# A change to a kernel

A Trainium2 kernel in raw Bass. Each change is traced through the code before it is run; then its result is given, and at the end why.

## The inputs

From the reference program:

~~~python
kernel_name = 'mk_adj_ffn_d1_adj_r2_8a59fe'
~~~

The reference program's inputs, by name, type and shape:

~~~text
x: float32 [8, 2048, 128]
adj: float32 [2048, 2048]
L0_gnn_W: float32 [128, 128]
L0_ffn_router_w: float32 [8, 128]
L0_ffn_w1: float32 [8, 128, 128]
L0_ffn_b1: float32 [8, 128]
L0_ffn_w2: float32 [8, 128, 128]
L0_ffn_b2: float32 [8, 128]
~~~

## The kernel

This version passes the check below. Parts that the changes do not touch are left out, as marked.

~~~python
import concourse.bass as bass
from concourse import mybir
from contextlib import ExitStack
FP32 = mybir.dt.float32
FP32R = mybir.dt.float32r
ALU = mybir.AluOpType
ACT = mybir.ActivationFunctionType
AX = mybir.AxisListType
P = 128
class Plan:
    pass
def wait(eng, semaphore, n):
    if not isinstance(n, int) or n > 0:
        eng.wait_ge(semaphore, n)
def block(m, k):
    return 16 * k + m if k < 8 else 16 * m + k - 120
def gnn_moe_kernel(nc, x, adj, gnn_w, router_w, w1, b1, w2, b2, out):
    B, N, D = x.shape
    E = router_w.shape[0]
    MB = N // P
    CW = 512
    Q = CW // P
    U = 2 * MB
    v = Plan()
    v.x, v.adj, v.gnn_w, v.router_w, v.w1, v.b1, v.w2, v.b2, v.out = x, adj, gnn_w, router_w, w1, b1, w2, b2, out
    v.B, v.N, v.D, v.E, v.MB, v.CW, v.Q, v.U = B, N, D, E, MB, CW, Q, U
# ... lines 27 to 35 left out
    with ctx:
        limit = nc.sbuf_usable_end
        cursor = [nc.sbuf_base]
        def sb(name, shape, dt, at=None):
            c = cursor if at is None else at
            size = 4
            for n in shape[1:]:
                size *= n
            c[0] = (c[0] + 63) // 64 * 64
            t = nc.alloc_sbuf_tensor_at(name, shape, dt, offset=c[0])
            c[0] += size
            return t
        def sem(name):
            return ctx.enter_context(nc.semaphore(name))
        v.banks = [ctx.enter_context(nc.psum_tensor(f"bank{i}", [P, 512], FP32)) for i in range(8)]
# ... lines 51 to 66 left out
        y0_at = cursor[0]
# ... lines 68 to 79 left out
        for i, start in enumerate((y0_at, misc, stage_at[1])):
            at = [start]
            v.low[i] = sb(f"low{i}", [P, N], FP32, at)
            v.up[i] = sb(f"up{i}", [P, MB - 1, P], FP32, at)
            ends[i] = at[0]
        assert ends[0] <= y0_at + (MB // 2) * CW * 4 and ends[2] <= stage_at[1] + 2 * N * 4
        setup_at = [ends[1]]
        v.col_sum = sb("col_sum", [P, MB, P], FP32, setup_at)
        v.deg_low = sb("deg_low", [P, MB, Q], FP32, setup_at)
        v.deg_row = sb("deg_row", [P, MB], FP32, setup_at)
        v.deg_raw = sb("deg_raw", [P, MB], FP32, setup_at)
        v.deg_none = sb("deg_none", [P, MB], FP32, setup_at)
        v.deg_safe = sb("deg_safe", [P, MB], FP32, setup_at)
        at = [setup_at[0]]
# ... lines 94 to 99 stand in the diff
        v.x_var = sb("x_var", [P, U, Q], FP32, at)
        v.x_rstd = sb("x_rstd", [P, U, Q], FP32, at)
        v.y_scale = sb("y_scale", [P, MB, Q], FP32, at)
        assert at[0] <= limit, at
        late = at[0]
        at = [misc]
        v.x_res = sb("x_res", [P, Q, P], FP32, at)
        v.x1 = sb("x1", [P, Q, P], FP32, at)
        v.z = sb("z", [P, Q, P], FP32, at)
        v.res = sb("res", [P, Q, P], FP32, at)
        v.router = sb("router", [P, 5, P], FP32R, at)
        v.z_hl = sb("z_hl", [P, 2, CW], FP32R, at)
        v.stats = sb("stats", [P, Q, 6], FP32, at)
# ... lines 113 to 140 left out
        at = [y0_at]
# ... lines 142 to 162 left out
        assert at[0] <= y0_at, at
        setup, graph, experts = setup_stage(nc, sem, v), graph_stage(nc, sem, v), expert_stage(nc, sem, v)
        with nc.Block() as block_:
# ... lines 166 to 176 left out
            def _(pe):
                setup.tensor(pe)
                graph.tensor(pe)
                experts.tensor(pe)
            @block_.scalar
            def _(act):
                setup.scalar(act)
                graph.scalar(act)
                experts.scalar(act)
            @block_.vector
            def _(dve):
                setup.vector(dve)
                graph.vector(dve)
# ... lines 190 to 198 stand in the diff
    x_var_done = sem("x_var_done")
    x_rstd_done = sem("x_rstd_done")
    y_scale_done = sem("y_scale_done")
    pr.xt_turned = xt_turned = sem("xt_turned")
    pr.xt_copied = xt_copied = sem("xt_copied")
    hw_done = sem("hw_done")
    pr.hw_kept = hw_kept = sem("hw_kept")
    hw_scaled = sem("hw_scaled")
    KEPT_RAW = pr.KEPT_RAW = 4
    y1_made = sem("y1_made")
    y1_hi_done = sem("y1_hi_done")
# ... lines 210 to 222 stand in the diff
    def average_w(pe):
        pe.matmul(ps_p[1][:, 0:P], v.mean_of[:, :], v.gnn_w_sb[:, :], start=True, stop=True).then_inc(w_mean_done, 1)
    def centre_w(dve):
        dve.wait_ge(w_mean_done, 1)
        dve.tensor_tensor(out=v.gnn_w_sb[:, :], in0=v.gnn_w_sb[:, :], in1=ps_p[1][:, 0:P],
                          op=ALU.subtract).then_inc(w_centred, 1)
    def statistics(dve, k):
        raw = v.x_raw[slot(k)]
        dve.wait_ge(x_in[slot(k)], loads_until(k))
        for q in range(Q):
            dve.bn_stats(out=v.x_stats[:, q, :], in_=raw[:, q, :])
        dve.drain()
        for q in range(Q):
            last = dve.bn_aggr(out=v.x_mv[:, q, 0:2], in_=v.x_stats[:, q, :])
        last.then_inc(x_mv_done, 1)
        dve.wait_ge(x_mv_done, k + 1)
        dve.tensor_reduce(out=v.x_var[:, k, :], in_=v.x_mv[:, :, 1:3], axis=AX.X, op=ALU.add).then_inc(x_var_done, 1)
    def invert(pool, ks):
        a, b = ks[0], ks[-1] + 1
        pool.wait_ge(x_var_done, b)
        pool.tensor_tensor(out=v.x_rstd[:, a:b, :].rearrange("p k q -> p (k q)"),
                           in0=v.x_var[:, a:b, :].rearrange("p k q -> p (k q)"), in1=v.neg_half[:, 0:Q * (b - a)],
                           op=ALU.pow).then_inc(x_rstd_done, b - a)
    def scale_kept(pool, k):
        _, m = place(k)
        pool.wait_ge(x_rstd_done, k + 1)
        pool.wait_ge(hw_kept, k + 1)
# ... lines 250 to 252 left out
    def wait_scaled(eng, k):
        eng.wait_ge(hw_scaled, min(k + 1, KEPT_RAW))
        if k >= KEPT_RAW:
            eng.wait_ge(hw_kept, k + 1)
# ... lines 257 to 259 left out
        pool.tensor_scalar(v.y_scale[:, m, :], v.x_rstd[:, k, :], v.d_inv[:, m:m + 1], None,
                           ALU.mult).then_inc(y_scale_done, 1)
    def turn_x(pe, k):
        pe.wait_ge(x_in[slot(k)], loads_until(k))
        wait(pe, xt_copied, k)
        for q in range(Q):
            last = pe.transpose(ps_x[:, q * P:(q + 1) * P], v.x_raw[slot(k)][:, q, :], v.ident[:, :])
        last.then_inc(xt_turned, 1)
    def copy_x(act, k):
        act.wait_ge(xt_turned, k + 1)
        wait(act, hw_done, k - 1)
        act.activation(v.x_t[k % 2][:, :], ps_x[:, :], ACT.Copy).then_inc(xt_copied, 1)
    def project(pe, k):
# ... lines 273 to 282 stand in the diff
            last = pe.matmul(ps_p[k][:, q * P:(q + 1) * P], v.x_t[k % 2][:, q * P:(q + 1) * P], v.gnn_w_sb[:, :],
                             start=True, stop=True)
        last.then_inc(hw_done, 1)
    def keep(act, k):
        _, m = place(k)
        act.wait_ge(hw_done, k + 1)
        if k < KEPT_RAW:
            act.activation(v.hw0[:, m, :], ps_p[k][:, :], ACT.Copy).then_inc(hw_kept, 1)
        else:
            act.wait_ge(x_rstd_done, k + 1)
            for q in range(Q):
                last = act.activation(v.hw0[:, m, q * P:(q + 1) * P], ps_p[k][:, q * P:(q + 1) * P], ACT.Identity,
                                      scale=v.x_rstd[:, k, q:q + 1])
            last.then_inc(hw_kept, 1)
    def scale(dve, k):
# ... lines 298 to 304 left out
        dve.tensor_tensor(out=v.y1_whole[m][:, :].rearrange("p (q f) -> p q f", f=P),
                          in0=ps_p[k][:, :].rearrange("p (q f) -> p q f", f=P),
# ... lines 307 to 316 left out
    pr.load, pr.average_w, pr.centre_w, pr.statistics, pr.invert = load, average_w, centre_w, statistics, invert
    pr.scale_kept, pr.scale_by_d, pr.turn_x, pr.copy_x, pr.project = scale_kept, scale_by_d, turn_x, copy_x, project
    pr.keep, pr.scale, pr.high, pr.low, pr.wait_scaled = keep, scale, high, low, wait_scaled
    return pr
def stage_program(nc, sem, v):
    MB, Q = v.MB, v.Q
    ps_t = [v.banks[2], v.banks[3]]
    st = Plan()
    diag_done = sem("diag_done")
    st.s_turned = s_turned = sem("s_turned")
    st.hi_made = hi_made = sem("hi_made")
    st.lo_made = lo_made = sem("lo_made")
    st.acc_done = sem("acc_done")
    st.stage_out = [sem(f"stage_out{i}") for i in range(2)]
    def column(u):
        return MB - 1 - u
    def n_groups(u):
        return (column(u) + Q - 1) // Q
    def blocks(u, g):
        i = n_groups(u) - 1 - g
# ... lines 337 to 343 stand in the diff
            return FIRST.index((u, g)) + 1
        return st.ops_before[u] + (1 if g is None else 2 + g)
    def turn_index(u, g):
        return turned_first.index((u, g)) if u < 2 else st.groups_before[u] + g
    part_turned = turned_first + [(u, g) for u in range(2, MB) for g in range(n_groups(u))]
    st.ops_until = [max(ops_with(u, g) for g in [None] + list(range(n_groups(u)))) for u in range(MB)]
    def ops_for(u, m):
        return ops_with(u, None if m >= column(u) else n_groups(u) - 1 - m // Q)
    st.ops_for = ops_for
    def direct(u):
        n = column(u)
        if n < 8:
            return v.s_tri[:, 17 * n:16 * n + 16, :]
        return v.s_tri[:, 17 * n - 120:16 * 15 + n - 120 + 1:16, :]
    def diagonal(dve, u):
        n = column(u)
        dve.wait_ge(v.deg_step, v.deg_steps_until(n))
        b = block(n, n)
        dve.scalar_tensor_tensor(out=v.s_tri[:, b, :], in0=v.ident[:, :], scalar=v.deg_neg[:, n:n + 1],
                                 in1=v.s_tri[:, b, :], op0=ALU.mult, op1=ALU.add).then_inc(diag_done, 1)
    def high_direct(act, u):
        n = column(u)
        act.wait_ge(diag_done, u + 1)
        if u == 1:
            act.wait_ge(v.summed, v.all_groups)
        wait(act, st.acc_done, u - 1)
        wait(act, st.stage_out[u % 2], 16 * (u // 2))
        act.activation(v.stage[u % 2][:, 0, n:MB, :], direct(u), ACT.Copy).then_inc(hi_made, 1)
    def low_direct(dve, u):
        n = column(u)
        dve.wait_ge(hi_made, ops_with(u, None))
        dve.tensor_tensor(out=v.stage[u % 2][:, 1, n:MB, :], in0=direct(u),
                          in1=v.stage[u % 2][:, 0, n:MB, :].bitcast(FP32), op=ALU.subtract).then_inc(lo_made, 1)
    def turn_group(pe, u, g):
        n, G = column(u), turn_index(u, g)
        a, b = blocks(u, g)
        if G >= 2:
            pe.wait_ge(lo_made, ops_with(*part_turned[G - 2]))
        for m in range(a, b):
            i = m - a
            last = pe.transpose(ps_t[G % 2][:, i * P:(i + 1) * P], v.s_tri[:, block(n, m), :], v.ident[:, :])
        last.then_inc(s_turned, 1)
    def high_group(act, u, g):
        G = turn_index(u, g)
        a, b = blocks(u, g)
        act.wait_ge(s_turned, G + 1)
        act.activation(v.stage[u % 2][:, 0, a:b, :].rearrange("p m f -> p (m f)"), ps_t[G % 2][:, 0:(b - a) * P],
                       ACT.Copy).then_inc(hi_made, 1)
    def low_group(dve, u, g):
        G = turn_index(u, g)
        a, b = blocks(u, g)
        dve.wait_ge(hi_made, ops_with(u, g))
        dve.tensor_tensor(out=v.stage[u % 2][:, 1, a:b, :].rearrange("p m f -> p (m f)"),
                          in0=ps_t[G % 2][:, 0:(b - a) * P],
                          in1=v.stage[u % 2][:, 0, a:b, :].rearrange("p m f -> p (m f)").bitcast(FP32),
                          op=ALU.subtract).then_inc(lo_made, 1)
    st.n_groups, st.diagonal, st.high_direct, st.low_direct = n_groups, diagonal, high_direct, low_direct
    st.turn_group, st.high_group, st.low_group = turn_group, high_group, low_group
    return st
def setup_stage(nc, sem, v):
    E, MB, CW, Q, N = v.E, v.MB, v.CW, v.Q, v.N
# ... lines 405 to 409 left out
    summed = v.summed = sem("summed")
    relued = v.relued = sem("relued")
    col_added = sem("col_added")
    col_done = sem("col_done")
    zeroed = sem("zeroed")
    deg_step = v.deg_step = sem("deg_step")
    d_ready = v.d_ready = sem("d_ready")
    d_out_made = v.d_out_made = sem("d_out_made")
    y_hi_done = sem("y_hi_done")
    y_lo_done = v.y_lo_done = sem("y_lo_done")
    small_in = v.small_in = sem("small_in")
    v.small_loads = 3
    ROWS = list(range(MB - 1, -1, -1))
    SET = [r % 3 if r < 8 else 3 + (r - 8) % 6 for r in range(MB)]
    HALVES = [(2, 0), (2, 1), (0, 0), (0, 1), (1, 0), (1, 1)]
    FREED_BY = [None, None, None, 0, 1, 2, 3, 4, 5, 5, 6, 6, 7, 7, 8, 9]
    low = low + [v.low[i][:, h * N // 2:(h + 1) * N // 2] for i, h in HALVES]
# ... lines 427 to 446 stand in the diff
        return [a <= n < b for a, b in PARTS].index(True)
    v.deg_steps_until = lambda n: STEPS * part_of(n) + STEPS
    pr = v.pr = project_program(nc, sem, v)
    st = v.st = stage_program(nc, sem, v)
    def jobs(r):
        return range(job_first[r], job_first[r + 1]) if 0 <= r < MB else range(0)
    def row_part(j, a, b):
        if a < 8:
            return s_tri[:, 16 * a + j:16 * (b - 1) + j + 1:16, :]
        return s_tri[:, 16 * j + a - 120:16 * j + b - 120, :]
    def sync(sp):
        for r, j in enumerate(ROWS):
            s = SET[r]
            for k in jobs(r):
                pr.load(sp, k)
            if r >= 3:
                sp.wait_ge(summed, first_group[FREED_BY[r] + 1])
            sp.dma_start(low[s][:, 0:(j + 1) * P], v.adj[j * P:(j + 1) * P, 0:(j + 1) * P]).then_inc(low_in[s], 16)
# ... lines 465 to 470 stand in the diff
        pool.memset(v.mean_of[:, :], 1.0 / P).then_inc(consts_made, 1)
        pool.memset(v.neg_half[:, :], -0.5).then_inc(consts_made, 1)
        pool.memset(v.col_sum[:, MB - 1, :], 0.0).then_inc(consts_made, 1)
        for e in range(E):
            pool.memset(v.rev_iota[:, :, e:e + 1], float(E - e)).then_inc(consts_made, 1)
        pool.wait_ge(consts_made, 5 + E)
        pool.affine_select(out=ident[:, :], in_=ident[:, :], compare_op=ALU.not_equal, fill=1.0,
                           base=0, pattern=[[-1, P]], channel_multiplier=1).then_inc(consts_made, 1)
        def add_columns(j):
            pool.wait_ge(relued, until_row(j))
            wait(pool, col_added, 14 - j)
            for a, b in ((0, min(j, 8)), (8, j)):
                if b > a:
                    into = v.col_sum[:, a:b, :]
                    held = row_part(MB - 1, a, b) if j == MB - 2 else into
                    last = pool.tensor_tensor(out=into, in0=held, in1=row_part(j, a, b), op=ALU.add)
            last.then_inc(col_added, 1)
        def root(p):
            a, b = PARTS[p]
            pool.wait_ge(deg_step, STEPS * p + 4)
            pool.tensor_tensor(out=v.d_inv[:, a:b], in0=v.deg_safe[:, a:b], in1=v.neg_half[:, a:b],
                               op=ALU.pow).then_inc(d_ready, 1)
        for r, j in enumerate(ROWS):
            if r < 4:
                pr.invert(pool, jobs(r))
            for k in jobs(r - 1):
                if k < pr.KEPT_RAW:
                    pr.scale_kept(pool, k)
            if r >= 4 and jobs(r):
# ... lines 500 to 508 stand in the diff
            act.dma_start(v.rwt_sb[:, :], v.router_w.rearrange("e d -> d e")).then_inc(small_in, 16)
            act.dma_start(v.b1_sb[:, :], v.b1.rearrange("e h -> h e")).then_inc(small_in, 16)
        def relu(r, j, g):
            n = first_group[r] + g
            act.wait_ge(summed, n + 1)
            row = row_part(j, Q * g, min(Q * g + Q, j + 1))
            act.activation(row, row, ACT.Relu, accum_out=v.deg_low[:, j, g:g + 1]).then_inc(relued, 1)
        def y_high(m):
            act.wait_ge(d_ready, part_of(m) + 1)
            pr.wait_scaled(act, MB - 1 - m)
            if m < 8:
                act.wait_ge(summed, first_group[12])
# ... lines 521 to 551 stand in the diff
            n = first_group[r] + g
            s = SET[r]
            if g == 0:
                same = [i for i in range(r + 1) if SET[i] == s]
                pe.wait_ge(low_in[s], 16 * len(same))
                if j:
                    pe.wait_ge(up_in[s], 16 * len([i for i in same if ROWS[i]]))
            if n >= 36:
                pe.wait_ge(summed, n - 1)
            elif n >= 3:
                pe.wait_ge(summed, n - 2)
            for k in range(Q * g, min(Q * g + Q, j + 1)):
                src = up[s][:, k, :] if k < j else low[s][:, j * P:(j + 1) * P]
                i = k - Q * g
                last = pe.transpose(ps_a(n)[:, i * P:(i + 1) * P], src, ident[:, :])
            last.then_inc(turned, 1)
        def column_sum(k):
            if k == MB - 2:
                column = s_tri[:, block(MB - 1, k), :]
                pe.wait_ge(relued, until_row(MB - 1))
            else:
                column = v.col_sum[:, k, :]
                wait(pe, col_added, min(14 - k, 14))
# ... lines 575 to 596 stand in the diff
        dve.wait_ge(zeroed, 2)
        def add(r, j, g):
            n = first_group[r] + g
            s = SET[r]
            dve.wait_ge(turned, n + 1)
            a, b = Q * g, min(Q * g + Q, j + 1)
            dve.tensor_tensor(out=row_part(j, a, b),
                              in0=ps_a(n)[:, 0:(b - a) * P].rearrange("p (a f) -> p a f", f=P),
                              in1=low[s][:, a * P:b * P].rearrange("p (a f) -> p a f", f=P),
                              op=ALU.add).then_inc(summed, 1)
        def add_columns(j):
            dve.wait_ge(relued, until_row(j))
            dve.wait_ge(col_added, 14 - j)
            into = v.col_sum[:, 0:j, :]
            dve.tensor_tensor(out=into, in0=into, in1=row_part(j, 0, j), op=ALU.add).then_inc(col_added, 1)
        def degrees(p):
            a, b = PARTS[p]
            first = STEPS * p
            dve.wait_ge(relued, until_row(a))
            dve.tensor_reduce(out=v.deg_row[:, a:b], in_=v.deg_low[:, a:b, :], axis=AX.X, op=ALU.add).then_inc(deg_step, 1)
            dve.wait_ge(deg_step, first + 1)
            dve.wait_ge(col_done, MB - a)
            dve.tensor_tensor(out=v.deg_raw[:, a:b], in0=ps_d[p][:, a:b], in1=v.deg_row[:, a:b], op=ALU.add).then_inc(deg_step, 1)
            dve.wait_ge(deg_step, first + 2)
            dve.tensor_scalar(v.deg_none[:, a:b], v.deg_raw[:, a:b], 0.0, None, ALU.is_le).then_inc(deg_step, 1)
            dve.wait_ge(deg_step, first + 3)
            dve.scalar_tensor_tensor(out=v.deg_safe[:, a:b], in0=v.deg_raw[:, a:b], scalar=0.5, in1=v.deg_none[:, a:b],
                                     op0=ALU.mult, op1=ALU.add).then_inc(deg_step, 1)
            dve.wait_ge(deg_step, first + 4)
            dve.tensor_scalar(v.deg_neg[:, a:b], v.deg_safe[:, a:b], -2.0, None, ALU.mult).then_inc(deg_step, 1)
        def outward():
            dve.wait_ge(d_ready, len(PARTS))
            dve.tensor_scalar(v.d_out[:, :], v.d_inv[:, :], -0.5, None, ALU.mult).then_inc(d_out_made, 1)
        def y_low(m):
            dve.wait_ge(y_hi_done, MB - m)
            dve.scalar_tensor_tensor(out=v.y0_lo[:, m, :], in0=v.hw0[:, m, :], scalar=v.d_inv[:, m:m + 1],
# ... lines 633 to 668 stand in the diff
def graph_stage(nc, sem, v):
    B, E, MB, CW, Q, U, T = v.B, v.E, v.MB, v.CW, v.Q, v.U, v.T
    ident, pr, st = v.ident, v.pr, v.st
    acc = [v.banks[0], v.banks[1]]
    ps_z, ps_r = v.banks[6], v.banks[7]
    acc_done = st.acc_done
    stage_in = [sem(f"stage_in{i}") for i in range(2)]
    evicted = sem("evicted")
    x_res_in = sem("x_res_in")
    x1_done = sem("x1_done")
    mv_done = sem("mv_done")
    var_done = sem("var_done")
    rstd_done = sem("rstd_done")
# ... lines 682 to 714 left out
    def jobs(u):
        return [MB + 2 * (u - 8), MB + 2 * (u - 8) + 1] if 8 <= u < MB else []
# ... lines 717 to 725 left out
    def landed(eng, sems, u):
        if u > MB:
            eng.wait_ge(sems[1], 16 * (u - MB))
        elif u > 0:
            eng.wait_ge(sems[0], 16 * u)
    def sync(sp):
# ... lines 732 to 741 left out
        def load_x(u):
            wait(sp, x1_done, u)
# ... lines 744 to 751 left out
        sp.wait_ge(v.summed, v.all_groups)
        for u in range(U):
# ... lines 754 to 758 left out
            for k in jobs(u + 1):
                pr.load(sp, k)
# ... lines 761 to 773 left out
    def tensor(pe):
        def turn_z(u):
            pe.wait_ge(z_done, u + 1)
            wait(pe, z_lo_done, u)
# ... lines 778 to 780 left out
        def route(u):
# ... lines 782 to 787 left out
            if i == 0:
                wait(pe, logits_turned, u // 4)
# ... lines 790 to 792 left out
        def between(u, i):
            ks = jobs(u)
            groups = range(st.n_groups(u + 1)) if u + 1 < MB else range(0)
            if i == 2:
                if ks:
                    pr.turn_x(pe, ks[0])
                for g in groups[0:2]:
                    st.turn_group(pe, u + 1, g)
            if ks and i == 6:
                pr.project(pe, ks[0])
                pr.turn_x(pe, ks[1])
            if ks and i == 9:
                pr.project(pe, ks[1])
            if i == 12:
                if u > 2:
                    turn_z(u - 1)
                for g in groups[2:4]:
                    st.turn_group(pe, u + 1, g)
# ... lines 811 to 813 left out
                turn_z(0)
            if u == 2 and i == 14:
                route(0)
            if u == 3 and i == 3:
                turn_z(1)
            if u == 3 and i == 11:
                route(1)
        def products(u, m, s, out, i):
            h = half(u)
            y_hi, y_lo = (v.y0_hi[:, m, :], v.y0_lo[:, m, :]) if h == 0 else (v.y1[m][:, 0, :], v.y1[m][:, 1, :])
            s_hi, s_lo = v.stage[s][:, 0, m, :], v.stage[s][:, 1, m, :]
            pe.matmul(out[:, :], s_hi, y_hi, start=(i == 0), stop=False)
            pe.matmul(out[:, :], s_hi, y_lo, start=False, stop=False)
# ... lines 827 to 834 stand in the diff
            if part == 1:
                pe.wait_ge(v.summed, v.all_groups)
            if part == 2:
                pe.wait_ge(v.relued, v.all_groups)
            for m in range(MB - 1, 7, -1) if part < 2 else range(7, -1, -1):
                if u == 0:
# ... lines 841 to 851 stand in the diff
                s = u % 2
                order = range(MB - 1, -1, -1)
            else:
                s = (u + 1) % 2
                if node_block(u) >= 2:
                    pe.wait_ge(stage_in[s], 16 * (node_block(u) // 2))
                order = range(MB)
            wait(pe, evicted, u - 1)
            out = acc[u % 2]
            for i, m in enumerate(order):
                if h == 0:
                    pe.wait_ge(st.lo_made, st.ops_for(u, m))
                if u == MB:
# ... lines 865 to 869 left out
    def scalar(act):
        def evict(u):
            act.wait_ge(acc_done, u + 1)
            wait(act, res_done, u)
# ... lines 874 to 876 left out
        def copy_z(u):
            act.wait_ge(zt_done, u + 1)
            wait(act, logits_done, u)
# ... lines 880 to 893 left out
        for u in range(U):
            ahead = u + 1 < MB
            ks = jobs(u)
            if u and u != 2:
                evict(u - 1)
            if ahead and u:
                st.high_direct(act, u + 1)
            for g in range(4):
# ... lines 902 to 906 left out
                if ks and g < 2:
                    pr.copy_x(act, ks[g])
                if ks and g >= 2:
                    pr.high(act, ks[g - 2])
                if u and ahead and g < st.n_groups(u + 1):
                    st.high_group(act, u + 1, g)
# ... lines 913 to 921 left out
    def gpsimd(pool):
        def finish_unit(u):
# ... lines 924 to 927 left out
            wait(pool, zt_done, u)
# ... lines 929 to 934 left out
            pool.tensor_tensor(out=v.res[:, :, :], in0=v.x1[:, :, :], in1=v.z[:, :, :], op=ALU.add).then_inc(res_done, 1)
        pool.wait_ge(v.summed, v.all_groups)
# ... lines 937 to 946 left out
        for u in range(U):
            if u:
                finish_unit(u - 1)
            if jobs(u + 1):
                pr.invert(pool, jobs(u + 1))
                for k in jobs(u + 1):
# ... lines 953 to 961 left out
    def vector(dve):
        def mid(u):
            dve.wait_ge(evicted, u + 1)
            dve.wait_ge(x_res_in, 16 * (u + 1))
            dve.tensor_tensor(out=v.x1[:, :, :], in0=v.x1[:, :, :], in1=v.x_res[:, :, :], op=ALU.add).then_inc(x1_done, 1)
# ... lines 967 to 970 left out
            wait(dve, z_done, u)
# ... lines 972 to 975 left out
            dve.tensor_scalar(v.var_eps[:, :], v.mv[:, :, 1], v.EPS, None, ALU.add).then_inc(var_done, 1)
# ... lines 977 to 980 left out
        def turn_logits(batch):
            dve.wait_ge(logits_done, 4 * batch + 4)
            wait(dve, gate_turned, batch)
            dve.transpose(v.gate_parts[:, :, :].rearrange("p t c -> p (t c)"), ps_r[:, :]).then_inc(logits_turned, 1)
            dve.wait_ge(logits_turned, batch + 1)
            dve.tensor_tensor(out=v.logits[:, :, :], in0=v.gate_parts[:, :, 0:E], in1=v.gate_parts[:, :, E:2 * E],
                              op=ALU.add).then_inc(logits_added, 1)
# ... lines 988 to 990 left out
        def largest(batch, n):
# ... lines 992 to 996 left out
            if n == 0:
                wait(dve, exp_done, batch)
# ... lines 999 to 1002 left out
        def first_of(batch, n):
# ... lines 1004 to 1013 left out
            if n == 0:
                dve.scalar_tensor_tensor(out=v.others[:, :, :], in0=chosen[:, :, :], scalar=-3.0e38, in1=values[:, :, :],
                                         op0=ALU.mult, op1=ALU.add).then_inc(route_step, 1)
                dve.wait_ge(route_step, k + 6)
        def add_picked(batch):
            first = STEPS * batch + STEPS_A
            dve.tensor_tensor(out=v.same[:, :, :], in0=v.is_1st[:, :, :], in1=v.is_2nd[:, :, :],
                              op=ALU.add).then_inc(route_step, 1)
            dve.wait_ge(exp_done, batch + 1)
            dve.tensor_reduce(out=v.sum_all[:, :], in_=v.expo[:, :, :], axis=AX.X, op=ALU.add)
# ... lines 1024 to 1027 left out
            dve.tensor_reduce(out=v.sum_top[:, :], in_=v.picked[:, :, :], axis=AX.X, op=ALU.add).then_inc(route_step, 1)
# ... lines 1029 to 1044 left out
        def turn_gates(batch):
# ... lines 1046 to 1048 left out
            else:
                wait(dve, gate_out[0], 64 * batch)
# ... lines 1051 to 1054 left out
        def routing(u):
# ... lines 1056 to 1062 left out
            for part, *of in mine:
                part(batch, *of)
# ... lines 1065 to 1067 left out
        for u in range(U):
            ahead = u + 1 < MB
            ks = jobs(u)
            if u > 2:
                mid(u - 1)
            if ahead and u:
                st.low_direct(dve, u + 1)
            for g in range(4):
# ... lines 1076 to 1081 left out
                if u and ahead and g < st.n_groups(u + 1):
                    st.low_group(dve, u + 1, g)
# ... lines 1084 to 1093 left out
            for k in jobs(u + 1):
                pr.statistics(dve, k)
# ... lines 1096 to 1102 left out
def graph_tail(parts, t):
    for part, *of in parts.get(t, []):
        part(*of)
def expert_stage(nc, sem, v):
    E, MB, CW, Q, U, R = v.E, v.MB, v.CW, v.Q, v.U, v.R
    ps_h = [v.banks[2], v.banks[3]]
    ps_o = [v.banks[0], v.banks[1]]
    ps_t = v.banks[5]
# ... lines 1111 to 1136 left out
    ps_half = [v.banks[5], v.banks[6]]
# ... lines 1138 to 1143 left out
    def weights_high(act):
        for i, high in enumerate((v.w1_hi, v.w2_hi)):
# ... lines 1146 to 1174 left out
    def load_unit(sp, h, s, u):
# ... lines 1176 to 1181 left out
        for half in range(2):
            first = half * E // 2
            wait(sp, gated_done, E * (u - 2) + first + E // 2 if not known else 0)
# ... lines 1185 to 1187 left out
            if half == 0:
                wait(sp, h_done, E * u - E)
                sp.dma_start(v.z_e[s][:, :, :].bitcast(FP32),
                             v.z_dram[bass.ds(u, 1)].rearrange("a p h n -> (a p) h n")).then_inc(z_in[s], 16)
        wait(sp, o_done, E * u - 2 * E + 1)
        for rows, part in (((0, 2 * E), (E, 3 * E)), ((2 * E, 3 * E), (E, 2 * E))):
            sp.dma_start(v.c_parts[s][rows[0]:rows[1], :].bitcast(FP32),
                         unit_gates[:, part[0]:part[1], :].rearrange("a e n -> (a e) n")).then_inc(c_in[s], 16)
        wait(sp, fin_done, u - 1)
        sp.dma_start(v.r_e[s][:, :],
                     v.res_dram[bass.ds(u, 1)].rearrange("a p n -> (a p) n")).then_inc(r_in[s], 16)
    def load_first(sp):
        for stored, count in v.half_stores[0]:
            sp.wait_ge(stored, count)
# ... lines 1202 to 1204 left out
    def sync(sp):
# ... lines 1206 to 1209 left out
        for stored, count in v.half_stores[1]:
            sp.wait_ge(stored, count)
# ... lines 1212 to 1239 left out
    def tensor(pe):
        def up_product(s, u, e):
# ... lines 1242 to 1245 left out
            wait(pe, gelu_done, t - 1)
# ... lines 1247 to 1249 left out
        def down_product(s, u, e):
            t = E * u + e
            if e == 0:
                wait(pe, ot_copied, u - 1)
# ... lines 1254 to 1261 left out
        def turn_out(u):
            pe.wait_ge(ot_copied, u + 1)
            wait(pe, fin_done, u)
# ... lines 1265 to 1270 left out
        def body(h, s, u):
            known = isinstance(u, int)
            for e in range(E):
# ... lines 1274 to 1276 left out
                elif not (known and u == 0):
# ... lines 1278 to 1292 left out
    def scalar(act):
        def gelu(u, e):
            t = E * u + e
            act.wait_ge(h_done, t + 1)
            wait(act, gated_done, t - R + 1)
            act.activation(v.act_h[e % R][:, :], ps_h[e % 2][:, :], ACT.Gelu,
                           bias=v.b1_sb[:, e:e + 1]).then_inc(gelu_done, 1)
        def high(u, e):
            t = E * u + e
            act.wait_ge(gated_done, t + 1)
            wait(act, o_done, t - R + 1)
            act.activation(v.g_hi[e % R][:, :], v.gated[e % R][:, :], ACT.Copy).then_inc(hi_done, 1)
        def copy_out(u, s):
            act.wait_ge(o_done, E * u + E)
            wait(act, o_turned, u)
            act.activation(v.o_t[:, :], ps_o[s][:, :], ACT.Copy).then_inc(ot_copied, 1)
        def body(h, s, u):
            known = isinstance(u, int)
            for e in range(E):
# ... lines 1312 to 1314 left out
                elif not (known and u == 0):
# ... lines 1316 to 1327 left out
    def vector(dve):
        def scale(u, s, e):
# ... lines 1330 to 1333 left out
            wait(dve, hi_done, t - R + 1)
# ... lines 1335 to 1340 left out
        def finish(u, s):
            dve.wait_ge(o_turned, u + 1)
            dve.wait_ge(r_in[s], 8 * u + (16 - 8 * s))
            wait(dve, stored[s], 8 * u - 8 * s)
            dve.tensor_tensor(out=v.fin[s][:, :], in0=ps_t[:, :], in1=v.r_e[s][:, :], op=ALU.add).then_inc(fin_done, 1)
        def body(h, s, u):
            known = isinstance(u, int)
            for e in range(E):
# ... lines 1349 to 1351 left out
                elif not (known and u == 0):
# ... lines 1353 to 1361 left out
        for i in range(2):
            dve.wait_ge(half_turned, i + 1)
            dve.tensor_tensor(out=v.fin[1][:, i * HW:(i + 1) * HW], in0=ps_half[i][:, 0:HW],
                              in1=v.r_e[1][:, i * HW:(i + 1) * HW], op=ALU.add).then_inc(half_done, 1)
# ... lines 1366 to 1383 left out
~~~

## The check

Each version is built for the chip and then run in the instruction-level simulator with its race detector on. The run must end, and the outputs must be finite and agree with the reference within bounds. A version can fail by a data race, a semaphore race, a deadlock, NaN or inf, wrong values, a read of memory that it has not written, or a refusal by the build. The simulator fills memory that was never written with NaN and refuses most reads of bytes that still belong to an earlier tile.

## Change 1, to the kernel above

~~~diff
--- before.py
+++ after.py
@@ -94,6 +94,8 @@
         v.x_raw = [sb(f"x_raw{i}", [P, Q, P], FP32, at) for i in range(2)]
         early = [stage_at[0]]
         v.x_raw += [sb(f"x_raw{i}", [P, Q, P], FP32, early) for i in (2, 3)]
+        last_raw = [y0_at]
+        v.x_raw += [sb(f"x_raw{i}", [P, Q, P], FP32, last_raw) for i in (4, 5)]
         v.x_t = [sb(f"x_t{i}", [P, CW], FP32, at) for i in range(2)]
         v.x_stats = sb("x_stats", [P, Q, 6], FP32, at)
         v.x_mv = sb("x_mv", [P, Q, 3], FP32, at)
@@ -190,9 +192,10 @@
                 experts.vector(dve)
 def project_program(nc, sem, v):
     Q, CW, MB = v.Q, v.CW, v.MB
-    ps_x, ps_p = v.banks[4], [v.banks[5] if k % 2 or k >= v.MB else v.banks[3] for k in range(v.U)]
+    BANK = [3 if k in (0, 2, 4, 6) else 6 if k in (12, 14) else 5 for k in range(v.U)]
+    ps_x, ps_p = v.banks[4], [v.banks[b] for b in BANK]
     pr = Plan()
-    x_in = [sem(f"x_in{i}") for i in range(4)]
+    x_in = [sem(f"x_in{i}") for i in range(6)]
     w_mean_done = sem("w_mean_done")
     w_centred = sem("w_centred")
     pr.x_mv_done = x_mv_done = sem("x_mv_done")
@@ -210,13 +213,18 @@
     pr.y1_lo_done = y1_lo_done = sem("y1_lo_done")
     def place(k):
         return (0, MB - 1 - k) if k < MB else (1, k - MB)
+    SLOT = [k % 4 if k < 12 else (0, 1, 5, 4)[k - 12] if k < MB else k % 2 for k in range(v.U)]
     def slot(k):
-        return k % 4 if k < MB else k % 2
+        return SLOT[k]
     def loads_until(k):
-        return 16 * (k // 4 + 1) if k < MB else 16 * (MB // 4 + (k - MB) // 2 + 1)
+        return 16 * SLOT[:k + 1].count(SLOT[k])
+    def last_before(names, k):
+        return max([i + 1 for i in range(k) if names[i] == names[k]] + [0])
     def load(sp, k):
         h, m = place(k)
-        free = k - 3 if k < MB else k - 1
+        if k in (14, 15):
+            sp.wait_ge(v.summed, v.until_tenth)
+        free = last_before(SLOT, k)
         wait(sp, xt_turned, free)
         wait(sp, x_mv_done, free)
         sp.dma_start(v.x_raw[slot(k)][:, :, :], v.x_units[h, m]).then_inc(x_in[slot(k)], 16)
@@ -273,10 +281,8 @@
         pe.wait_ge(xt_copied, k + 1)
         if k == 0:
             pe.wait_ge(w_centred, 1)
-        elif k < MB:
-            wait(pe, hw_kept, k - 1)
-        elif k == MB:
-            pe.wait_ge(hw_kept, k)
+        elif k <= MB:
+            wait(pe, hw_kept, last_before(BANK, k))
         else:
             pe.wait_ge(y1_made, k - MB)
         for q in range(Q):
@@ -337,7 +343,7 @@
         return Q * i, min(Q * i + Q, column(u))
     st.groups_before = [sum(n_groups(i) for i in range(u)) for u in range(MB + 1)]
     st.ops_before = [u + st.groups_before[u] for u in range(MB + 1)]
-    FIRST = [(0, None), (0, 0), (0, 1), (1, None), (1, 0), (1, 1), (0, 2), (0, 3), (1, 2), (1, 3)]
+    FIRST = [(0, 0), (0, 1), (0, None), (1, None), (1, 0), (1, 1), (0, 2), (1, 2), (0, 3), (1, 3)]
     turned_first = [part for part in FIRST if part[1] is not None]
     def ops_with(u, g):
         if u < 2:
@@ -427,20 +433,20 @@
     up = up + [v.up[i][:, h * MB // 2:h * MB // 2 + MB // 2 - 1, :] for i, h in HALVES]
     PARTS = [(8, 16), (0, 8)]
     STEPS = 5
-    LAST = 6
-    PARTS_AT = {14: ((0, 1),), 8: ((1, None), (1, 0), (1, 1)), 7: ((0, 2),), 5: ((0, 3),), 3: ((1, 2),), 1: ((1, 3),)}
-    RELU_AT = {13: 2, 12: 1, 11: 0}
-    ADD_AT = {13: 4, 11: 3, 10: 2, 9: 1}
-    JOBS = [2, 2, 2, 2, 1, 1, 1, 1, 1, 1, 1, 1, 0, 0, 0, 0]
+    LAST = 9
+    ROWS_APART = 12
+    JOBS = [2, 2, 2, 2, 0, 0, 0, 1, 1, 1, 1, 0, 0, 0, 0, 0]
+    EARLY = sum(JOBS)
     job_first = [sum(JOBS[:r]) for r in range(MB + 1)]
     def ps_a(n):
         return v.banks[(0, 1, 6)[n % 3] if n < 36 else (1, 6)[n % 2]]
     v.acc_free = 34
-    ps_d = [v.banks[2], v.banks[7]]
+    ps_d = [v.banks[7], v.banks[7]]
     def n_groups(j):
         return j // Q + 1
     first_group = [sum(n_groups(j) for j in ROWS[:r]) for r in range(MB + 1)]
     v.all_groups = first_group[MB]
+    v.until_tenth = first_group[11]
     def until_row(j):
         return first_group[MB - j]
     def part_of(n):
@@ -465,6 +471,8 @@
             if j:
                 sp.dma_start(up[s][:, 0:j, :],
                              v.adj[0:j * P, j * P:(j + 1) * P].rearrange("(i p) n -> p i n", p=P)).then_inc(up_in[s], 16)
+        for k in range(EARLY, MB):
+            pr.load(sp, k)
     def gpsimd(pool):
         pool.memset(ident[:, :], 0.0).then_inc(consts_made, 1)
         pool.memset(v.one_col[:, :], 1.0).then_inc(consts_made, 1)
@@ -500,9 +508,12 @@
                 pr.invert(pool, jobs(r))
             if LAST <= j <= MB - 2:
                 add_columns(j)
-            if r == 10:
+            if r == 9:
                 root(0)
+        pr.invert(pool, [EARLY])
         root(1)
+        for k in range(EARLY + 1, MB):
+            pr.invert(pool, [k])
     def scalar(act):
         act.dma_start(v.gnn_w_sb[:, :], v.gnn_w).then_inc(small_in, 16)
         with nc.allow_non_contiguous_dma(reason="small transposed constants"):
@@ -521,31 +532,54 @@
             act.activation(v.y0_hi[:, m, :], v.hw0[:, m, :], ACT.Identity,
                            scale=v.d_inv[:, m:m + 1]).then_inc(y_hi_done, 1)
         act.wait_ge(zeroed, 1)
-        for r, j in enumerate(ROWS):
+        for r, j in enumerate(ROWS[:ROWS_APART]):
             for k in jobs(r):
                 pr.copy_x(act, k)
-            if r > 12:
-                continue
             for g in range(n_groups(j)):
                 relu(r, j, g)
-            for k in jobs(r):
-                if k:
-                    pr.keep(act, k - 1)
-        act.wait_ge(pr.xt_turned, MB)
-        act.wait_ge(pr.x_mv_done, MB)
-        st.high_direct(act, 0)
-        st.high_group(act, 0, 0)
-        for m in range(MB - 1, -1, -1):
-            y_high(m)
-            if m in RELU_AT:
-                relu(MB - 1 - RELU_AT[m], RELU_AT[m], 0)
-            if m == 7:
-                pr.keep(act, MB - 1)
-            for u, g in PARTS_AT.get(m, ()):
-                if g is None:
-                    st.high_direct(act, u)
-                else:
-                    st.high_group(act, u, g)
+            for k in [k - 1 for k in jobs(r) if k] if r < 4 else [7] if r == 4 else [r] if r >= 8 else []:
+                pr.keep(act, k)
+            if r in (5, 6):
+                st.high_group(act, 0, r - 5)
+            if r == 10:
+                st.high_direct(act, 0)
+                y_high(15)
+                y_high(14)
+        y_high(13)
+        y_high(12)
+        relu(12, 3, 0)
+        y_high(11)
+        relu(13, 2, 0)
+        y_high(10)
+        relu(14, 1, 0)
+        y_high(9)
+        relu(15, 0, 0)
+        st.high_direct(act, 1)
+        st.high_group(act, 1, 0)
+        y_high(8)
+        st.high_group(act, 1, 1)
+        pr.copy_x(act, 12)
+        act.wait_ge(pr.xt_turned, EARLY)
+        act.wait_ge(pr.x_mv_done, EARLY)
+        st.high_group(act, 0, 2)
+        y_high(7)
+        pr.keep(act, 12)
+        pr.copy_x(act, 13)
+        y_high(6)
+        st.high_group(act, 1, 2)
+        pr.keep(act, 13)
+        pr.copy_x(act, 14)
+        y_high(5)
+        y_high(4)
+        st.high_group(act, 0, 3)
+        pr.keep(act, 14)
+        pr.copy_x(act, 15)
+        y_high(3)
+        st.high_group(act, 1, 3)
+        pr.keep(act, 15)
+        y_high(2)
+        y_high(1)
+        y_high(0)
     def tensor(pe):
         pe.wait_ge(consts_made, 6 + E)
         def turn(r, j, g):
@@ -575,22 +609,27 @@
             pe.matmul(ps_d[part_of(k)][:, k:k + 1], column, v.one_col[:, :], start=True, stop=True).then_inc(col_done, 1)
         pe.wait_ge(small_in, 16 * v.small_loads)
         pr.average_w(pe)
-        for r, j in enumerate(ROWS):
+        for r, j in enumerate(ROWS[:ROWS_APART]):
             for k in jobs(r):
                 pr.turn_x(pe, k)
-                if k:
+                if k and k != 8:
                     pr.project(pe, k - 1)
+            if r in (4, 11):
+                pr.project(pe, 7 if r == 4 else 11)
             for g in range(n_groups(j)):
                 turn(r, j, g)
-            if j + 2 < MB and r < 13:
-                column_sum(j + 2)
-            if r == 13:
-                pr.project(pe, MB - 1)
-        pe.wait_ge(deg_step, 2)
-        pe.wait_ge(pr.hw_kept, MB - 1)
-        for g in range(2):
-            st.turn_group(pe, 0, g)
-        v.column_sum = column_sum
+            if r == 5:
+                pe.wait_ge(relued, until_row(MB - 1))
+                st.turn_group(pe, 0, 0)
+            if r == 6:
+                pe.wait_ge(pr.hw_kept, 7)
+                st.turn_group(pe, 0, 1)
+                for k in (15, 14, 13, 12):
+                    column_sum(k)
+            if r == 8:
+                for k in (11, 10, 9, 8):
+                    column_sum(k)
+        v.column_sum, v.turn_last = column_sum, turn
     def vector(dve):
         dve.memset(v.deg_low[:, :, :], 0.0).then_inc(zeroed, 1)
         dve.memset(v.x_mv[:, :, 2:3], v.EPS).then_inc(zeroed, 1)
@@ -633,36 +672,61 @@
                                      in1=v.y0_hi[:, m, :].bitcast(FP32), op0=ALU.mult,
                                      op1=ALU.subtract).then_inc(y_lo_done, 1)
         pr.centre_w(dve)
-        for r, j in enumerate(ROWS):
-            if r < 9:
-                for k in jobs(r):
-                    pr.statistics(dve, k)
+        for r, j in enumerate(ROWS[:ROWS_APART]):
+            for k in jobs(r):
+                pr.statistics(dve, k)
             for g in range(n_groups(j)):
                 add(r, j, g)
-            if r >= 9:
-                for k in jobs(r):
-                    pr.statistics(dve, k)
-            if r == 9:
+            if r in (5, 6):
+                st.low_group(dve, 0, r - 5)
+            if r == 8:
                 degrees(0)
                 for u in range(2):
                     st.diagonal(dve, u)
-            if r == 11:
-                add_columns(5)
-        st.low_direct(dve, 0)
-        st.low_group(dve, 0, 0)
-        for m in range(MB - 1, -1, -1):
-            y_low(m)
-            if m in ADD_AT:
-                add_columns(ADD_AT[m])
-            for u, g in PARTS_AT.get(m, ()):
-                if g is None:
-                    st.low_direct(dve, u)
-                else:
-                    st.low_group(dve, u, g)
-                if (u, g) == (1, 0):
-                    degrees(1)
-            if m == 3:
-                outward()
+            if r == 9:
+                add_columns(8)
+            if r == 10:
+                st.low_direct(dve, 0)
+                y_low(15)
+                y_low(14)
+        y_low(13)
+        y_low(12)
+        add_columns(7)
+        add(12, 3, 0)
+        y_low(11)
+        add_columns(6)
+        add(13, 2, 0)
+        y_low(10)
+        add_columns(5)
+        add(14, 1, 0)
+        y_low(9)
+        add_columns(4)
+        add(15, 0, 0)
+        st.low_direct(dve, 1)
+        st.low_group(dve, 1, 0)
+        y_low(8)
+        add_columns(3)
+        add_columns(2)
+        add_columns(1)
+        st.low_group(dve, 1, 1)
+        pr.statistics(dve, 12)
+        degrees(1)
+        st.low_group(dve, 0, 2)
+        y_low(7)
+        pr.statistics(dve, 13)
+        y_low(6)
+        st.low_group(dve, 1, 2)
+        pr.statistics(dve, 14)
+        y_low(5)
+        y_low(4)
+        st.low_group(dve, 0, 3)
+        pr.statistics(dve, 15)
+        y_low(3)
+        st.low_group(dve, 1, 3)
+        y_low(2)
+        y_low(1)
+        outward()
+        y_low(0)
     stage = Plan()
     stage.sync, stage.gpsimd, stage.tensor, stage.scalar, stage.vector = sync, gpsimd, tensor, scalar, vector
     return stage
@@ -827,8 +891,51 @@
             last = pe.matmul(out[:, :], s_lo, y_hi, start=False, stop=(i == MB - 1))
             if i == MB - 1:
                 last.then_inc(acc_done, 1)
-        turns = [{12: ((1, 0), (1, 1))}, {14: ((0, 2),), 11: ((0, 3),)}, {6: ((1, 2),), 3: ((1, 3),)},
-                 {5: ((2, 0), (2, 1)), 2: ((2, 2), (2, 3))}]
+        def after_first(u, m):
+            if u == 0 and m >= 8:
+                if m == 14:
+                    v.turn_last(12, 3, 0)
+                if m == 12:
+                    v.turn_last(13, 2, 0)
+                if m == 11:
+                    v.turn_last(14, 1, 0)
+                    st.turn_group(pe, 1, 0)
+                    st.turn_group(pe, 1, 1)
+                if m == 10:
+                    v.turn_last(15, 0, 0)
+            elif m >= 8:
+                if m == 15:
+                    pr.turn_x(pe, 12)
+                if m == 13:
+                    for k in range(7, -1, -1):
+                        v.column_sum(k)
+                if m == 12:
+                    pr.project(pe, 12)
+                    pr.turn_x(pe, 13)
+                if m == 11:
+                    st.turn_group(pe, 0, 2)
+                if m == 10:
+                    pr.project(pe, 13)
+                    pr.turn_x(pe, 14)
+                if m == 9:
+                    st.turn_group(pe, 1, 2)
+            elif u == 0:
+                if m == 7:
+                    pr.project(pe, 14)
+                    pr.turn_x(pe, 15)
+                if m == 6:
+                    st.turn_group(pe, 0, 3)
+                if m == 5:
+                    pr.project(pe, 15)
+                if m == 4:
+                    st.turn_group(pe, 1, 3)
+            else:
+                if m == 5:
+                    st.turn_group(pe, 2, 0)
+                    st.turn_group(pe, 2, 1)
+                if m == 2:
+                    st.turn_group(pe, 2, 2)
+                    st.turn_group(pe, 2, 3)
         pe.wait_ge(v.summed, v.acc_free)
         for part in range(4):
             u = part % 2
@@ -841,11 +948,7 @@
                     pe.wait_ge(v.y_lo_done, MB - m)
                 pe.wait_ge(st.lo_made, st.ops_for(u, m))
                 products(u, m, u, acc[u], MB - 1 - m)
-                for unit_of, g in turns[part].get(m, ()):
-                    st.turn_group(pe, unit_of, g)
-            if part == 0:
-                for k in range(4, -1, -1):
-                    v.column_sum(k)
+                after_first(u, m)
         for u in range(2, U):
             h = half(u)
             if h == 0:
~~~

### Trace

Step 1. The hunks in order, with MB=16, Q=4, U=32.
- `x_raw` gains slots 4 and 5 at `y0_at`, 2 KiB per partition each.
- `BANK` puts projections k=0,2,4,6 in bank 3, 12 and 14 in bank 6, the rest in 5. `x_in` grows to six.
- `SLOT`, `loads_until` and `last_before` replace formulas; loads 14 and 15 wait on `summed`.
- `project` waits on `hw_kept` by bank.
- `FIRST` is reordered, which changes `hi_made`, `lo_made` and `s_turned` counts.
- `LAST`=9, new `JOBS`, both `ps_d` in bank 7, `until_tenth`.
- SP loads 12..15 after the rows; Pool moves `root(0)` to r=9 and inverts 12..15 at the end.
- ACT, PE and DVE run 12 rows, then written-out lists; the PE's last turns, projections and column sums move to `after_first`.

Step 2. Row counts. `n_groups` over j=15..0 is 4,4,4,4,3,3,3,3,2,2,2,2,1,1,1,1. `first_group` is 0,4,8,12,16,19,22,25,28,30,32,34,36,37,38,39,40. Jobs: k=0..7 in rows 0..3, 8..11 in rows 7..10, so `EARLY`=12.

Step 3. Are accumulators clear of late turns? `acc_free`=34: n=33 was the last in bank 0, and part 0 writes bank 0. n=34, 36, 38 use bank 1 and 35, 37, 39 bank 6. Turn 36 waits `summed` 35, turn 37 waits 36, so each waits for its bank's prior reader. Part 1 (bank 1) starts after `pe.wait_ge(v.summed, v.all_groups)`.

Step 4. Projection banks. k=12 in bank 6 has `last_before`=0, hence no `hw_kept` wait; its predecessor there is n=39, closed by the same 40 of part 1. k=14 waits 13, k=13 waits 12, k=15 waits 14, k=16 waits 16. `ps_p[1]` is still bank 5, so `average_w` is closed by `w_centred` at k=0. Bank 3 is shared with `ps_t[1]`: its first turn, (0,1), follows `pe.wait_ge(pr.hw_kept, 7)`, and k=6 is the last projection in bank 3. `turn_z` writes bank 6 only after ACT's `evict(0)`, queued behind `keep(14)`.

Step 5. Bank 7 for both halves, with `pe.wait_ge(deg_step, 2)` removed: can column 7 be written while `degrees(0)` reads columns 8..15? `column_sum(7)` is in part 1, after `summed` 40. DVE issues `add(15)` after `degrees(0)`, whose own `deg_step` waits show its PSUM read complete. The read itself waits `col_done` 8. Start flags clear bits, not data, and each column is one matmul.

Step 6. Counts against order. `turned_first` is (0,0),(0,1),(1,0),(1,1),(0,2),(1,2),(0,3),(1,3). The PE issues the first two at r=5 and 6, two at part 0 m=11, then part 1 m=11 and m=9, part 2 m=6 and m=4: same order. ACT's `hi_made` and DVE's `lo_made` both run (0,0),(0,1),(0,None),(1,None),(1,0),(1,1),(0,2),(1,2),(0,3),(1,3), exactly `FIRST`. G=2 waits `lo_made` 1, G=4 waits 5, G=7 waits 8, and G=8, which is (2,0), waits 9. Each names the last reader of that bank.

Step 7. Stage 0 is now written at r=5 while `x_raw[2]` and `x_raw[3]` lie at `stage_at[0]`. These cover bytes 0..4095, blocks 0..7 of the high half. (0,0) writes blocks 12..14 and (0,1) blocks 8..11; block 15 is direct; the low half begins at 8192. Blocks 4..7 come with (0,2), after `act.wait_ge(pr.xt_turned, EARLY)` and the `x_mv_done` wait. Slots 2 and 3 end with k=10 and 11, so both readers are finished. Stage 1 overlies `low[2]`; `high_direct(1)` waits all of `summed`.

Step 8. Slots 4 and 5 at `y0_at`: whose bytes are these? They are the first 4096 bytes of `low[0]`: set 0 (r=0,3,6) and set 5 (r=10). Row 11 is set 6, the upper half, from 4096. `until_tenth`=34 covers r=10. Both the diagonal transpose and `add` of that row are complete then.
The layout of `y0_hi` is left out, but `assert ends[0] <= y0_at + (MB // 2) * CW * 4` and the m<8 wait suggest block m at 2048·m. Then slot 4 (k=15) is `y0_hi[0]` and slot 5 (k=14) is `y0_hi[1]`. `y_high(1)` waits `hw_kept` 15 and `y_high(0)` waits 16. A keep follows `hw_done` (so the transpose) and `x_rstd_done` (so the statistics). Both readers precede the overwrite.
For k=16, slot 0 has count 5, so 80, and free is 13. k=17 is likewise slot 1's fifth load.

Step 9. Column sums. Pool adds j=14..9 (`col_added` 6), DVE 8..1 (to 14). `add_columns(8)` waits 6. Pool's j=9 is two instructions with the increment on the second, while DVE reads columns 0..7 from the first. The Trainium skill's GPSIMD page says each core begins the next instruction after its share of the former, so completion on all cores covers both. `row_part(8,0,8)` is a legal slice ending at b=8. `column_sum(0)` needs 14, all made before DVE's `low_group(1,1)`.

Step 10. Is there a cycle in the row loop? r=2: ACT `keep(4)` needs rstd 5; Pool inverts 4,5 before `scale_kept(2)`. r=4: `project(7)` waits `hw_kept` 6, made at r=3. r=8: `project(8)` needs 8, from `keep(7)` at r=4; k=8 skips the repeat of 7. r=8 `degrees(0)` waits column sums 15..8; column 8 needs Pool's j=9 add, made from relu r=6. r=9: Pool `invert(10)` then `root(0)`; ACT's `y_high(15)` comes at r=10. r=11: `project(11)` needs `keep(10)` of r=10.

Step 11. A cycle in parts 0 and 1? After m=14 turn 36 goes; DVE adds it after `y_low(12)`, ACT relus, then y 11 follows. m=12 gives turn 37, m=11 turn 38, m=10 turn 39; each precedes the product that awaits the next y. At m=8, `y_low(8)` needs (1,None),(1,0), whose turn was at m=11.
Part 1: `turn_x(12)` follows m=15; the column sums at m=13 need only DVE adds already reachable. `project(13)` at m=10 needs `copy_x(13)`, behind `high_group(0,2)` (turned at m=11), `y_high(7)` and `keep(12)`. `y_high(7)` needs `root(1)`, hence `invert(12)` and `degrees(1)`; statistics 12 precede `degrees(1)` on DVE. All are available.

Step 12. Part 2. m=7 needs `y_low(7)` and `lo_made` 7. `project(14)` needs `copy_x(14)` after `high_group(1,2)` (turned at part 1 m=9) and `keep(13)`. m=5 then `project(15)` needs `copy_x(15)` behind `high_group(0,3)`, turned at m=6, and `keep(14)`. m=3 needs `y_high(3)` after `copy_x(15)`; m=2 needs `keep(15)` and (1,3), turned after m=5 and m=4. No wait points to a later PE item.

Step 13. Late users of the setup buffers. `col_sum` and the degrees now live into part 1, and temporaries at `misc` may reach them. Pool's graph code comes after `invert(15)`, thus after `degrees(1)`; ACT and DVE likewise. SP's `x_res` lies at `misc` itself, in `low[1]`, freed by `summed` 40. Row 14's relu reaches the PE's (1,0) turn through `col_added`. Some graph lines are left out.

Step 14. No fault was found. The riskiest access is the load of k=14 and 15 over `low[0]` and later `y0_hi`; `sp.wait_ge(v.summed, v.until_tenth)` closes its front and the `hw_kept` wait in `wait_scaled` its end. What remains is unseen layout. The forecast is a pass.

Verdict before the run: it passes the check (chance of passing: 84 in 100).

### Result

The version passed the check. It also gave the right result on a Trainium2 chip.

## Why change 1 passed

A near version deadlocked:

~~~text
DeadlockException: Deadlock detected!
simulate(): machine quiescent with 47 timeline(s) still parked — deadlock:
  core 0 I-1761: parked on SemWait { wait: SyncWait { sync_type: semaphore, id: 146, ant_name: Some("hw_kept"), wait_mode: sem_ge_imm, wait_value: Some(10), wait_reg: None }, receive_overhead_ns: 29 }
  core 0 I-261: parked on SemWait { wait: SyncWait { sync_type: semaphore, id: 120, ant_name: Some("summed"), wait_mode: sem_ge_imm, wait_value: Some(32), wait_reg: None }, receive_overhead_ns: 0 }
[cut]
~~~

From that version to this one:

~~~diff
--- before.py
+++ after.py
@@ -538,9 +538,6 @@
             for g in range(n_groups(j)):
                 relu(r, j, g)
-            for k in jobs(r) if r < 4 else range(r - 1, r) if r in (8, 9, 10, 11) else range(7, 8) if r == 4 else ():
-                if k and r < 4:
-                    pr.keep(act, k - 1)
-                elif r >= 4:
-                    pr.keep(act, k)
+            for k in [k - 1 for k in jobs(r) if k] if r < 4 else [7] if r == 4 else [r] if r >= 8 else []:
+                pr.keep(act, k)
             if r in (5, 6):
                 st.high_group(act, 0, r - 5)
@@ -628,5 +625,5 @@
                 pe.wait_ge(pr.hw_kept, 7)
                 st.turn_group(pe, 0, 1)
-                for k in (14, 13, 12):
+                for k in (15, 14, 13, 12):
                     column_sum(k)
             if r == 8:
~~~

The rule comes from the code: a wait may not ask for more increments than can be issued without passing it. The easiest place to break is `degrees(0)` on DVE at r=8. It waits `dve.wait_ge(col_done, MB - a)`, which is 8. The PE now supplies 8: `for k in (15, 14, 13, 12):` at r=6 and `for k in (11, 10, 9, 8):` at r=8. Column 15 is the zeroed `col_sum` block, so its sum is easily dropped.

The near version sent only 14, 13, 12, so `col_done` stopped at 7 and DVE, by the code, hung with `summed` at 30. Row 9's adds never came. ACT stuck in row 9's relu, ahead of that row's keep, so `hw_kept` stayed 9. The message fits: likely PE's `project(10)` waits `hw_kept` 10, and likely SP's last row load waits `summed` 32. The DVE wait itself is not among the lines printed.

The other differing lines kept k=7 again at r=8, then 8, 9, 10 at r=9 to 11, never 11. That alone would still give the counts the PE awaits, one projection too early, and leave k=11 unkept (not run). Now `[r] if r >= 8` keeps 8 to 11, each in the row whose PE loop projects it.

The trace in hindsight. The forecast was right. Step 10 decided it, with "column sums 15..8" and `keep(10)` placed at r=10; Step 5 had already set the `col_done` wait at 8. Step 10 did not add up `hw_kept` row by row: 7 after r=3, 8 after r=4, 9 to 12 after r=8 to 11. Step 8 rested on a guessed layout of `y0_hi` and Step 13 on left-out graph lines. The pass, in the simulator and on the chip, gives no sign of a fault there, though it does not print that layout.

To carry over. When work is moved between hand-placed rows of several engines, total each semaphore's increments up to each wait, including sums over zeroed blocks, and check that each index is issued exactly once and in the row where its producer runs or a later one.
